# A change to a kernel

A Trainium2 kernel in raw Bass. Each change is traced through the code before it is run; then its result is given, and at the end why.

## The inputs

From the reference program:

~~~python
kernel_name = 'mk_xattn_ffn_d1_seqx_r8_776fa1'
_drawn_inputs = setup_inputs
def setup_inputs(seed: int=0):
    np.random.seed(seed)
    _w = jnp.asarray
    def _rec_inputs():
        import jax
        import jax.numpy as jnp
        _rk = jax.random.key(seed)
        x = 7.22e-05 + 1 * jax.random.normal(jax.random.fold_in(_rk, 1), (16, 128, 256), jnp.float32)
        _lenS = 128 - jax.random.randint(jax.random.fold_in(_rk, 7), (16,), 0, max(1, 128 // 4) + 1, jnp.int32)
        _lenS2 = 128 - jax.random.randint(jax.random.fold_in(_rk, 8), (16,), 0, max(1, 128 // 4) + 1, jnp.int32)
        _ctx_512P = jax.random.normal(jax.random.fold_in(_rk, 11), (16, 16, 64), jnp.float32)
        _ctx_512c = jax.random.dirichlet(jax.random.fold_in(_rk, 511), 0.3 * jnp.ones((16,), jnp.float32), (16, 128))
        _ctx_512t = jnp.einsum('bsk,bkd->bsd', _ctx_512c, _ctx_512P)
        _ctx_512t = _ctx_512t * jax.lax.rsqrt(jnp.mean(jnp.square(_ctx_512t)) + 1e-12) * 0.953939
        ctx_512 = -0.000514642 + 1.00011 * (_ctx_512t + 0.3 * jax.random.normal(jax.random.fold_in(_rk, 611), (16, 128, 64), jnp.float32))
        return (x, ctx_512)
    x, ctx_512 = _rec_inputs()
    def _L0_xattn_setup():
        import jax, jax.numpy as jnp
        import numpy as np
        import math
        NUM_Q_HEADS = 32
        NUM_KV_HEADS = 8
        key = jax.random.key(seed)
        k1, k2, k3 = jax.random.split(key, 3)
        B, S, E = (2, 256, 256)
        kv_E = NUM_KV_HEADS * (E // NUM_Q_HEADS)
        q = jax.random.normal(k1, (B, S, E), dtype=jnp.float32)
        k = jax.random.normal(k2, (B, S, kv_E), dtype=jnp.float32)
        v = jax.random.normal(k3, (B, S, kv_E), dtype=jnp.float32)
        return {'q': q, 'k': k, 'v': v}
    _L0_xattn_all = _L0_xattn_setup()
    _L0_xattn_in = {k: v for k, v in _L0_xattn_all.items() if k in ()}
    del _L0_xattn_all
    def _L0_ffn_setup():
        import jax, jax.numpy as jnp
        import numpy as np
        NUM_ACT = 2
        key = jax.random.key(seed)
        k1, k2, k3, k4, k5 = jax.random.split(key, 5)
        B, S, D, I, E = (4, 64, 256, 512, 8)
        x = jax.random.normal(k1, (B, S, D), dtype=jnp.float32)
        gate_w = jax.random.normal(k2, (E, D), dtype=jnp.float32) * 0.02
        w1 = jax.random.normal(k3, (E, I, D), dtype=jnp.float32) * 0.02
        w2 = jax.random.normal(k4, (E, D, I), dtype=jnp.float32) * 0.02
        w3 = jax.random.normal(k5, (E, I, D), dtype=jnp.float32) * 0.02
        return {'x': x, 'gate_w': gate_w, 'w1': w1, 'w2': w2, 'w3': w3}
    _L0_ffn_all = _L0_ffn_setup()
    _L0_ffn_in = {k: v for k, v in _L0_ffn_all.items() if k in ('gate_w', 'w1', 'w2', 'w3')}
    del _L0_ffn_all
    return {'x': x, 'ctx_512': ctx_512, 'L0_ffn_gate_w': _L0_ffn_in['gate_w'], 'L0_ffn_w1': _L0_ffn_in['w1'], 'L0_ffn_w2': _L0_ffn_in['w2'], 'L0_ffn_w3': _L0_ffn_in['w3']}
def setup_inputs(seed=0):
    import zlib
    import numpy as np
    out = dict(_drawn_inputs(seed))
    spreads = {}
    factors = {'L0_ffn_gate_w': 5.254, 'L0_ffn_w1': 4.615, 'L0_ffn_w2': 4.568, 'L0_ffn_w3': 4.567}
    for name, (base, spread) in spreads.items():
        noise = np.random.default_rng([zlib.crc32(name.encode()), seed]).standard_normal(out[name].shape)
        drawn = base * np.exp(spread * noise) if base else spread * noise
        out[name] = jnp.asarray(drawn.astype(out[name].dtype))
    for name, factor in factors.items():
        out[name] = (out[name] * factor).astype(out[name].dtype)
    return out
~~~

## The kernel

This version passes the check below. Parts that the changes do not touch are left out, as marked.

~~~python
from contextlib import ExitStack
import concourse.bass as bass
from concourse import mybir
from concourse.bass import IndirectOffsetOnAxis
ALU = mybir.AluOpType
ACT = mybir.ActivationFunctionType
AX = mybir.AxisListType
F32 = mybir.dt.float32
BF16 = mybir.dt.bfloat16
F32R = mybir.dt.float32r
I32 = mybir.dt.int32
U32 = mybir.dt.uint32
P = 128
B, D, KV, G, HD = 16, 256, 8, 4, 8
H = KV * G
T = B * P
E, F, TOPK = 8, 512, 2
KC, FC = D // P, F // P
# ... lines 19 to 24 left out
QUAD = 4
STRIP = P // QUAD
# ... lines 27 to 39 stand in the diff
def constants():
    import numpy as np
# ... lines 42 to 51 left out
def build(nc, x, kT, v, gateT, w1T, w3T, w2T, cf, ci, out):
# ... lines 53 to 55 left out
    with ExitStack() as ctx:
# ... lines 57 to 59 left out
        def sb1(name, shape, dt=F32):
            return attention.enter_context(nc.sbuf_tensor(name, shape, dt))
        def sem(name):
            return ctx.enter_context(nc.semaphore(name))
        def sems(name, n):
            return [sem(f"{name}{i}") for i in range(n)]
        w2 = sb("w2", [P, E * FC * D])
        gate = sb("gate", [P, KC, E])
        cst = sb("cst", [P, C_END])
        tok_id = sb("tok_id", [P, B + 1], I32)
        ident = cst[:, C_ID:C_ID + P]
        identb = sb("identb", [P, P], BF16)
        trib = sb("trib", [P, P], BF16)
        onesb = sb("onesb", [P, P], BF16)
# ... lines 74 to 94 left out
        kst = sb1("kst", [P, KR, KV * P], BF16)
# ... lines 96 to 108 left out
        x2 = sb1("x2", [P, 2, D])
        stat1 = sb1("stat1", [P, B, 6])
        mv1 = sb1("mv1", [P, B, 2])
        rs1 = sb1("rs1", [P, 5, B])
# ... lines 113 to 119 stand in the diff
        topi = sb1("topi", [P, 2, 8], U32)
        topf = sb1("topf", [P, 2, TOPK])
        hot = sb1("hot", [P, 2, TOPK, E])
        hotb = sb1("hotb", [P, 2, E], BF16)
        seen = sb1("seen", [P, 2, E], BF16)
        dlt = sb1("dlt", [P, 3, 2])
# ... lines 126 to 130 left out
        whi = sb("whi", [P, 2, E * KC * F], F32R)
# ... lines 132 to 139 left out
        bank = [ctx.enter_context(nc.psum_tensor(f"bank{i}", [P, 512], F32)) for i in range(8)]
# ... lines 141 to 143 left out
        ps_a, ps_b = bank[6], bank[7]
        ps_h1, ps_h3 = bank[0:2], bank[2:4]
        ps_g, ps_y, ps_x = bank[4], bank[5], bank[6]
        in_id, in_small, in_k = sem("in_id"), sem("in_small"), sem("in_k")
        in_w13, in_w2 = sems("in_w13", 2), sem("in_w2")
        in_x, in_res, in_v = sems("in_x", XR), sems("in_res", 2), sems("in_v", VR)
# ... lines 150 to 173 stand in the diff
        ROUTE, POS, DST, TABLE = 9, 3, 1, 14
        R_LG, R_TOP, R_DLT, R_IDX, R_IDF, R_HOT = 1, 3, 4, 6, 7, 8
# ... lines 176 to 183 stand in the diff
        ROLLED = (NT - FIRST - 1) // RING
        def tile_loop(engine, tile):
# ... lines 186 to 203 left out
        def _(sp):
            def load_x(b):
                if b >= XR:
                    sp.wait_ge(norm1, b - XR + 1)
                sp.dma_start(xin[:, b % XR, :], x[b * P:(b + 1) * P, :]).then_inc(in_x[b % XR], 16)
# ... lines 209 to 232 left out
            def write_q(b):
                sp.wait_ge(q_last, b + 1)
                sp.dma_start(qparts_d[b].rearrange("c j p s -> p (c j) s"),
                             qp[:, b % 2].rearrange("p c j s -> p (c j) s"))\
                    .then_inc(qparts_out[b % 2], 16)
            def stack_q(b):
# ... lines 239 to 247 left out
            def lay_neg(b):
                sp.wait_ge(negT_read, b + 1)
                if b >= QR:
                    sp.wait_ge(e_ready, 8 * (b - QR + 1))
# ... lines 252 to 259 stand in the diff
                    sp.wait_ge(in_w13[n % 2], 16 * (n // 2))
                sp.dma_start(w13[:, w, c:c + E * KC * F // W_PIECES],
                             (w1T, w3T)[w][:, c:c + E * KC * F // W_PIECES]).then_inc(in_w13[n % 2], 16)
# ... lines 263 to 266 left out
            for b in range(4):
                load_x(b)
            store_k(0, 1, 0, 3)
            store_k(1, 3, 3, 2)
# ... lines 271 to 285 stand in the diff
                    load_w13(2 * i)
                    load_w13(2 * i + 1)
                elif 4 <= i < 12:
# ... lines 289 to 302 stand in the diff
            pad_experts(sp, 0)
            sp.wait_ge(table, TABLE)
            def load_tile(j, u, r4):
# ... lines 306 to 312 stand in the diff
                    sp.wait_ge(xT_ready, j - RING + 1)
# ... lines 314 to 317 left out
        def _(pool):
# ... lines 319 to 324 left out
            def add_res(b):
                pool.wait_ge(y_step, 2 * b + 2)
                pool.wait_ge(in_res[b % 2], 16 * (b // 2 + 1))
                if b >= 2:
                    pool.wait_ge(x2_out[b % 2], 16 * (b // 2))
# ... lines 330 to 358 stand in the diff
                def then(ins):
                    n[0] += 1
                    ins.then_inc(done, 1)
                    pool.wait_ge(done, n[0])
                for _ in range(2):
# ... lines 364 to 366 left out
                    then(pool.tensor_tensor(f, f, h, ALU.mult))
                    then(pool.tensor_scalar(f, f, 15 / 8, None, ALU.add))
                    then(pool.tensor_tensor(y, y, f, ALU.mult))
                then(pool.tensor_tensor(nm, mv[:, lo:hi, 0], y, ALU.mult))
# ... lines 371 to 380 stand in the diff
                    pool.wait_ge(qparts_out[b % 2], 16 * (b // 2))
# ... lines 382 to 414 stand in the diff
            def add_out(j, r4):
                pool.wait_ge(y2_read, j + 1)
                pool.wait_ge(meta_done, j + 1)
                pool.indirect_dma_start(
                    out, IndirectOffsetOnAxis(ap=meta[:, r4, 0:1].bitcast(I32), axis=0),
                    ys[:, r4, :], None, compute_op=ALU.add).then_inc(added[r4], 16)
                pool.wait_ge(added[r4], ring_count(j, r4) + 16)
            for j in range(NT):
                add_out(j, j % RING)
# ... lines 424 to 435 stand in the diff
            def score_group(b, g):
                if g == 0:
                    pe.wait_ge(qst_in[b % QR], 16 * len(RUNS) * (b // QR + 1))
                    pe.wait_ge(kst_in[b % KR], 16 * (b // KR + 1))
# ... lines 440 to 449 left out
            def neg_transpose(b, ranked):
# ... lines 451 to 470 left out
            def pv(b, r):
# ... lines 472 to 481 left out
            def y_transpose(b, routed):
# ... lines 483 to 485 left out
                if routed >= 0:
                    pe.wait_ge(route, ROUTE * routed + R_LG)
                for g in range(G):
# ... lines 489 to 558 stand in the diff
                if not known_below(j, 1):
                    pe.wait_ge(xhi_done, j)
                    pe.wait_ge(xlo_done, j)
                for c in range(KC):
# ... lines 563 to 608 left out
        def _(act):
# ... lines 610 to 623 left out
            def q_part1(b):
                act.wait_ge(qT_ready, b + 1)
                if b >= 2:
                    act.wait_ge(qparts_out[b % 2], 16 * (b // 2))
                act.activation(qp[:, b % 2, :, 0, :], ps_a[:, 0:D].rearrange("p (c s) -> p c s", c=KC), ACT.Copy).then_inc(q_part, 1)
            def q_part2(b):
                act.wait_ge(q_res, b + 1)
                act.activation(qp[:, b % 2, :, 1, :], qres[:, :, :], ACT.Copy).then_inc(q_part, 1)
            def copy_oT(b):
                act.wait_ge(pv_done, ROUNDS * (b + 1))
                if b >= 1:
# ... lines 635 to 644 stand in the diff
                if b >= 2:
                    act.wait_ge(neg_in[(b - 2) % QR], 16 * ((b - 2) // QR + 1))
# ... lines 647 to 653 stand in the diff
                if r >= QR:
                    act.wait_ge(pv_done, ROUNDS * B)
                elif r >= 0:
                    act.wait_ge(e_ready, 8 * (max(b for b in range(B) if b % QR == r) + 1))
# ... lines 658 to 721 stand in the diff
                if not known_below(j, 2):
                    act.wait_ge(h3_ready, j - 1)
                act.activation(xhi[:, u, :], ps_x[:, 0:D], ACT.Copy).then_inc(xhi_done, 1)
# ... lines 725 to 748 left out
        def _(dve):
# ... lines 750 to 753 left out
            def stats1(b):
                dve.wait_ge(in_x[b % XR], 16 * (b // XR + 1))
                stats(b, xin[:, b % XR, :], stat1[:, b, :], mv1[:, b, :], ln1)
            def stats2(b):
                dve.wait_ge(x2_ready, b + 1)
                stats(b, x2[:, b % 2, :], stat2[:, b, :], mv2[:, b, :], ln2)
            def guess(rs, mv, lo, hi, n, done):
                dve.tensor_scalar(rs[:, 0, lo:hi], mv[:, lo:hi, 1], EPS, None, ALU.add).then_inc(done, 1)
                dve.wait_ge(done, 2 * n + 1)
                dve.tensor_scalar(rs[:, 1, lo:hi].bitcast(I32), rs[:, 0, lo:hi].bitcast(I32), -0.5,
                                  float(0x5F3759DF), ALU.mult, ALU.add).then_inc(done, 1)
            def guess_rows(n):
# ... lines 766 to 777 stand in the diff
                    dve.wait_ge(done, n[0])
                for _ in range(2):
                    then(dve.tensor_tensor(h, y, y, ALU.mult))
                    then(dve.tensor_tensor(h, h, v, ALU.mult))
# ... lines 782 to 785 left out
            def q_residual1(b):
                dve.wait_ge(q_part, 2 * b + 1)
                if b >= 1:
                    dve.wait_ge(q_last, b)
                dve.tensor_tensor(qres[:, :, :], ps_a[:, 0:D].rearrange("p (c s) -> p c s", c=KC),
                                  qp[:, b % 2, :, 0, :], ALU.subtract).then_inc(q_res, 1)
            def maxima(b, g):
                dve.wait_ge(s_ready, 8 * b + g + 1)
                dve.tensor_reduce(negm[:, b % 2, g * G:(g + 1) * G],
                                  ps_s[(8 * b + g) % 3][:, :].rearrange("p (h t) -> p h t", h=G), AX.X, ALU.max,
                                  negate=True).then_inc(max_done, 1)
# ... lines 797 to 811 left out
            def normalise(b, k):
# ... lines 813 to 824 left out
            def read_logits(p):
                n = ROUTE * p
                dve.wait_ge(lg_ready, p + 1)
                dve.tensor_copy(lg[:, :, :].rearrange("p u e -> p (u e)"), ps_b[:, 0:2 * E]).then_inc(route, 1)
                dve.wait_ge(route, n + R_LG)
                dve.max(top[:, 0, :], lg[:, 0, :]).then_inc(route, 1)
                dve.max(top[:, 1, :], lg[:, 1, :]).then_inc(route, 1)
            def choose(p):
# ... lines 833 to 841 left out
            def mark(p):
                n = ROUTE * p
                dve.wait_ge(route, n + R_IDF)
                if p >= 1:
                    dve.wait_ge(pos_step, POS * (p - 1) + 2)
                dve.tensor_tensor(hot[:, :, :, :].rearrange("p u k e -> p (u k) e"),
                                  cst[:, None, C_IOTA:C_IOTA + E].broadcast_to((P, 2 * TOPK, E)),
                                  topf[:, :, :].rearrange("p u k -> p (u k)")[:, :, None]
# ... lines 850 to 872 stand in the diff
                dve.tensor_tensor(dst[:, :], ps_b[:, 0:E], cst[:, C_BASE:C_BASE + E], ALU.add).then_inc(table, DST)
            def place(p):
                n = POS * p
                dve.wait_ge(rank_ready, p + 1)
                dve.tensor_tensor(pos[:, :, :], ps_a[:, 0:2 * E].rearrange("p (u e) -> p u e", u=2),
                                  cst[:, None, C_BASE:C_BASE + E].broadcast_to((P, 2, E)), ALU.add)\
                    .then_inc(pos_step, 1)
                dve.wait_ge(pos_step, n + 1)
                dve.tensor_tensor(posk[:, :, :, :], hot[:, :, :, :],
# ... lines 882 to 963 stand in the diff
                ins.then_inc(table, 1)
# ... lines 965 to 975 left out
            link(dve.tensor_reduce(tx[:, :], gn[:, :, :], AX.X, ALU.add))
            link(dve.tensor_tensor(tx[:, :], tiles, tx[:, :], ALU.subtract))
            link(dve.tensor_scalar(ta[:, :], te[:, :], float(REGION), None, ALU.mult))
# ... lines 979 to 985 stand in the diff
                if not known_below(j, RING):
                    dve.wait_ge(added[r4], ring_count(j, r4))
                dve.tensor_copy(meta[:, r4, :], xs[:, r4, D:D + 2]).then_inc(meta_done, 1)
# ... lines 989 to 1015 left out
def kernel(x, ctx_512, L0_ffn_gate_w, L0_ffn_w1, L0_ffn_w2, L0_ffn_w3):
# ... lines 1017 to 1023 left out
    def lay_values(c):
        strips = np.zeros((T, KV, STRIP), np.float32)
        for k, kv in enumerate(KV_AT):
            first = k // QUAD * HALF
# ... lines 1028 to 1050 left out
~~~

## The check

Each version is built for the chip and then run in the instruction-level simulator with its race detector on. The run must end, and the outputs must be finite and agree with the reference within bounds. A version can fail by a data race, a semaphore race, a deadlock, NaN or inf, wrong values, a read of memory that it has not written, or a refusal by the build. The simulator fills memory that was never written with NaN and refuses most reads of bytes that still belong to an earlier tile. The race detector takes semaphore waits and drains, with what follows from them, as order. Queue order serves between TensorE's matmuls and transposes, except in the row-tile case below; on another engine it does not order a compute instruction's write after an earlier compute instruction's read, whatever the distance. It also counts as data races, when nothing orders them, two engines on one PSUM bank and 32-partition quadrant, reads included; two matmuls from different row tiles of one tiling mode into one bank and quadrant; and two Pool instructions in which different Q7 cores both read or both write the same 16 partitions, the cores being counted from each operand's start partition. A wait on an engine's compute instruction covers its earlier compute instructions. Most reads of SBUF or PSUM bytes last written under another tensor's name are refused, padding included.

## Change 1, to the kernel above

~~~diff
--- before.py
+++ after.py
@@ -27,13 +27,17 @@
 ROUNDS = KV // QUAD
 HALF = STRIP // ROUNDS
 KV_AT = [2 * (k % QUAD) + k // QUAD for k in range(KV)]
-XR, KR, VR, QR = 8, 4, 3, 3
-PAIRS = B // 2
+XR, KR, VR, QR = 8, 4, 3, 4
 GROUPS = [(0, 1), (1, 4), (4, 8), (8, 12), (12, 16)]
+UNITS = [(b, b + 2) for b in range(0, B - 2, 2)] + [(B - 2, B - 1), (B - 1, B)]
+LAST = len(UNITS) - 1
+def rows_gone(p):
+    return sum(16 * TOPK * (hi - lo) for lo, hi in UNITS[p % 2:p + 1:2])
+PAIR_OF_ONES = 1 + 0x3F80 / 2 ** 23
 FILL = (1, 0, 1, 1, 1, 0, 1, 1)
 REGION = T + P
 RW = D + 2
-SPLIT, EARLY = 512, 11
+SPLIT, EARLY, BY_POOL = 512, 5, 8
 NT = (TOPK * T + E * (P - 1)) // P
 RING = 4
 C_ID, C_TRI, C_ONE, C_IOTA, C_BASE, C_TILE, C_END = 0, 128, 256, 384, 392, 400, 400 + NT
@@ -113,7 +117,7 @@
         stat2 = sb1("stat2", [P, B, 6])
         mv2 = sb1("mv2", [P, B, 2])
         rs2 = sb1("rs2", [P, 5, B])
-        rows = sb1("rows", [P, 2, TOPK, RW])
+        rows = sb1("rows", [P, 4, TOPK, RW])
         xn2T = sb1("xn2T", [P, 2, KC, P])
         lg = sb1("lg", [P, 2, E])
         top = sb1("top", [P, 2, 8])
@@ -150,24 +154,24 @@
         kstack_out, kst_in = sem("kstack_out"), sems("kst_in", KR)
         qparts_out, qst_in = sems("qparts_out", 2), sems("qst_in", QR)
         neg_in = sems("neg_in", QR)
-        x2_out, rows_out = sems("x2_out", 2), sem("rows_out")
+        x2_out, rows_out = sems("x2_out", 2), sems("rows_out", 2)
         pad_row, pads_out = sem("pad_row"), sem("pads_out")
         const_b, k_split, q_zero = sem("const_b"), sem("k_split"), sem("q_zero")
         ln1, ln2, guess1, guess2 = sem("ln1"), sem("ln2"), sem("guess1"), sem("guess2")
-        root0, root1, root2 = sem("root0"), sem("root1"), sem("root2")
+        root0, root1, root2, root3 = sem("root0"), sem("root1"), sem("root2"), sem("root3")
         norm1, norm2, q_last = sem("norm1"), sem("norm2"), sem("q_last")
         qT_ready, q_part, q_res = sem("qT_ready"), sem("q_part"), sem("q_res")
         s_ready, max_done = sem("s_ready"), sem("max_done")
         neg_step, negT_ready, negT_read = sem("neg_step"), sem("negT_ready"), sem("negT_read")
         e_ready, exp_done, pv_done = sem("e_ready"), sem("exp_done"), sem("pv_done")
         oT_read, y_ready, y_step = sem("oT_read"), sem("y_ready"), sem("y_step")
-        x2_ready, row_copied, tok_put = sem("x2_ready"), sem("row_copied"), sem("tok_put")
+        x2_ready, row_copied, tok_put = sem("x2_ready"), sems("row_copied", 3), sem("tok_put")
         xT2_ready, xT2_read, lg_ready, route = sem("xT2_ready"), sem("xT2_read"), sem("lg_ready"), sem("route")
         w_exp, w_step = sem("w_exp"), sem("w_step")
         seen_ready, rank_ready, pos_step = sem("seen_ready"), sem("rank_ready"), sem("pos_step")
         cnt_ready, table = sem("cnt_ready"), sem("table")
         xs_in = sems("xs_in", RING)
-        hi_done, lo_early, lo_late = sem("hi_done"), sem("lo_early"), sem("lo_late")
+        hi_done, lo_pool, lo_late = sem("hi_done"), sem("lo_pool"), sem("lo_late")
         xT_ready, xhi_done, xlo_done, h1_ready, h3_ready = sem("xT_ready"), sem("xhi_done"), sem("xlo_done"), sem("h1_ready"), sem("h3_ready")
         sil_done, g_done, gT_ready, gT_read = sem("sil_done"), sem("g_done"), sem("gT_ready"), sem("gT_read")
         y2_ready, y2_read, meta_done, added = sem("y2_ready"), sem("y2_read"), sem("meta_done"), sems("added", RING)
@@ -176,8 +180,7 @@
         ROOT0, ROOT = 11, 14
         W_PIECES = 8
         N_SPLIT = 2 * E * KC * F // SPLIT
-        HI_ORDER = [*range(EARLY), *range(EARLY + 4, EARLY + 12), *range(EARLY, EARLY + 4), *range(EARLY + 12, N_SPLIT)]
-        LATE = N_SPLIT - EARLY
+        LATE = N_SPLIT - BY_POOL
         def split_column(m):
             return m // (N_SPLIT // 2), (m % (N_SPLIT // 2)) * SPLIT
         FIRST = RING + 1
@@ -252,8 +255,10 @@
                 sp.dma_start(qst[NEG_ROW:P, b % QR, :, :],
                              negT[:, b % 2, :]).then_inc(neg_in[b % QR], 16)
             def copy_rows(p):
-                sp.wait_ge(norm2, 2 * p + 2)
-                sp.dma_start(rows[:, :, 1, 0:D], rows[:, :, 0, 0:D]).then_inc(row_copied, 16)
+                lo, hi = UNITS[p]
+                sp.wait_ge(norm2, hi)
+                first, last = lo % 4, lo % 4 + hi - lo
+                sp.dma_start(rows[:, first:last, 1, 0:D], rows[:, first:last, 0, 0:D]).then_inc(row_copied[p % 3], 16)
             def load_w13(n):
                 w, c = n // W_PIECES, n % W_PIECES * (E * KC * F // W_PIECES)
                 if n >= 2:
@@ -271,15 +276,17 @@
             store_k(2, 4, 5, 1)
             for b in range(4, XR):
                 load_x(b)
-            for i in range(-3, B + 2):
-                if 0 <= i + 2 < B:
-                    stack_q(i + 2)
-                if i + 3 < B:
+            write_q(0)
+            load_x(XR)
+            for i in range(-3, B + 1):
+                if 0 <= i + 3 < B:
+                    stack_q(i + 3)
+                if 0 <= i + 3 < B:
                     load_k(i + 3)
-                if i + XR + 3 < B:
-                    load_x(i + XR + 3)
                 if 0 <= i + 1 < B:
                     load_v(i + 1)
+                if 0 <= i + 1 < B:
+                    lay_neg(i + 1)
                 if 0 <= i < B:
                     load_res(i)
                 if 0 <= i < 4:
@@ -289,14 +296,16 @@
                     load_w13(i + 4)
                 if 4 <= i < 4 + W_PIECES:
                     load_w2(i - 4)
-                if i % 2 == 1 and i >= 3:
+                if i + XR + 4 < B:
+                    load_x(i + XR + 4)
+                if i + 4 < B:
+                    write_q(i + 4)
+                if i % 2 == 1 and 3 <= i < B:
                     copy_rows((i - 3) // 2)
-                if 0 <= i + 3 < B:
-                    write_q(i + 3)
-                if 0 <= i + 1 < B:
-                    lay_neg(i + 1)
                 if 0 <= i - 1 < B:
                     store_x2(i - 1)
+            copy_rows(LAST - 1)
+            copy_rows(LAST)
             sp.wait_ge(pad_row, 3)
             sp.dma_start(out[T:T + P, :], pad[:, 0:D]).then_inc(pads_out, 16)
             sp.dma_start(slots_d[E * REGION:E * REGION + P, :], pad[:, :]).then_inc(pads_out, 16)
@@ -306,7 +315,8 @@
                 r = sp.value_load(row0[0:1, bass.ds(j, 1)], min_val=0, max_val=E * REGION)
                 if known_below(j, 1):
                     sp.wait_ge(pads_out, 16 * (E + 2))
-                    sp.wait_ge(rows_out, 64 * PAIRS)
+                    for p in (LAST - 1, LAST):
+                        sp.wait_ge(rows_out[p % 2], rows_gone(p))
                     for v_ in range(2):
                         sp.wait_ge(x2_out[v_], 16 * B // 2)
                 if not known_below(j, RING):
@@ -330,29 +340,31 @@
                     pool.wait_ge(norm2, b - 1)
                 pool.tensor_tensor(x2[:, b % 2, :], att[:, :], xres[:, b % 2, :], ALU.add).then_inc(x2_ready, 1)
             def put_tokens(p):
-                if p >= 1:
-                    pool.wait_ge(rows_out, 64 * p)
-                pool.tensor_copy(rows[:, :, :, D:D + 1].rearrange("p u k o -> p u (k o)").bitcast(I32),
-                                 tok_id[:, 2 * p:2 * p + 2, None].broadcast_to((P, 2, TOPK))).then_inc(tok_put, 1)
+                lo, hi = UNITS[p]
+                if 2 <= p < LAST:
+                    pool.wait_ge(rows_out[p % 2], rows_gone(p - 2))
+                held = rows[:, lo % 4:lo % 4 + hi - lo, :, D:D + 1].rearrange("p u k o -> p u (k o)")
+                pool.tensor_copy(held.bitcast(I32), tok_id[:, lo:hi, None].broadcast_to((P, hi - lo, TOPK)))\
+                    .then_inc(tok_put, 1)
             def add_seen(p):
                 pool.wait_ge(route, ROUTE * (p + 1))
                 if p >= 1:
                     pool.wait_ge(rank_ready, p)
-                pool.wait_ge(seen_ready, 2 * p + 1)
-                pool.tensor_tensor(seen[:, (p + 1) % 2, :], seen[:, p % 2, :], hotb[:, 0, :], ALU.add)\
-                    .then_inc(seen_ready, 1)
-                pool.wait_ge(seen_ready, 2 * p + 2)
-                pool.tensor_tensor(seen[:, (p + 1) % 2, :], seen[:, (p + 1) % 2, :], hotb[:, 1, :], ALU.add)\
-                    .then_inc(seen_ready, 1)
+                lo, hi = UNITS[p]
+                for b in range(lo, hi):
+                    pool.wait_ge(seen_ready, b + 1)
+                    pool.tensor_tensor(seen[:, (p + 1) % 2, :], seen[:, (p + (b > lo)) % 2, :], hotb[:, b - lo, :],
+                                       ALU.add).then_inc(seen_ready, 1)
             def scatter(p):
+                lo, hi = UNITS[p]
                 pool.wait_ge(pos_step, POS * (p + 1))
-                pool.wait_ge(row_copied, 16 * (p + 1))
+                pool.wait_ge(row_copied[p % 3], 16 * (p // 3 + 1))
                 pool.wait_ge(w_step, 3 * (p + 1))
                 pool.wait_ge(tok_put, p + 1)
-                for n in range(2 * TOPK):
+                for n in range((hi - lo) * TOPK):
                     pool.indirect_dma_start(
                         slots_d, IndirectOffsetOnAxis(ap=slot[:, p % 2, n:n + 1], axis=0),
-                        rows[:, n // TOPK, n % TOPK, :], None).then_inc(rows_out, 16)
+                        rows[:, lo % 4 + n // TOPK, n % TOPK, :], None).then_inc(rows_out[p % 2], 16)
             def root(rs, mv, lo, hi, n, done):
                 v, y, h, f, nm = (rs[:, c, lo:hi] for c in range(5))
                 n = [ROOT * n]
@@ -371,10 +383,10 @@
                 then(pool.tensor_scalar(nm, nm, -1.0, None, ALU.mult))
             def root_rows(n):
                 pool.wait_ge(guess1, 2 * (n + 1))
-                root(rs1, mv1, *GROUPS[n], n - 1, root1)
-            def root_pair(p):
+                root(rs1, mv1, *GROUPS[n], n - 2, root1)
+            def root_unit(p):
                 pool.wait_ge(guess2, 2 * (p + 1))
-                root(rs2, mv2, 2 * p, 2 * p + 2, p, root2)
+                root(rs2, mv2, *UNITS[p], p, root2)
             def q_residual2(b):
                 pool.wait_ge(q_part, 2 * b + 2)
                 if b >= 2:
@@ -382,33 +394,43 @@
                 pool.tensor_tensor(qp[:, b % 2, :, 2, :], qres[:, :, :], qp[:, b % 2, :, 1, :], ALU.subtract)\
                     .then_inc(q_last, 1)
             def split_lo(n):
-                w, c = split_column(HI_ORDER[n])
+                w, c = split_column(n)
                 pool.wait_ge(hi_done, n + 1)
                 pool.tensor_tensor(wlo[:, w, c:c + SPLIT], w13[:, w, c:c + SPLIT],
-                                   whi[:, w, c:c + SPLIT], ALU.subtract).then_inc(lo_early, 1)
-            root_rows(1)
+                                   whi[:, w, c:c + SPLIT], ALU.subtract).then_inc(lo_pool, 1)
+            q_residual2(0)
+            q_residual2(1)
+            root_rows(2)
             pool.wait_ge(pad_row, 1)
             pool.wait_ge(in_small, 32)
             pool.tensor_copy(pad[:, D:D + 1].bitcast(I32), tok_id[:, B:B + 1]).then_inc(pad_row, 2)
-            for i in range(-3, B + 3):
-                if i == -3:
-                    q_residual2(0)
-                    root_rows(2)
-                if i % 2 == 1 and 3 <= i < B + 2:
-                    root_pair((i - 3) // 2)
+            for i in range(-2, B):
+                if i % 2 == 1 and i >= 3:
+                    root_unit((i - 3) // 2)
                     put_tokens((i - 3) // 2)
-                if i == 2 or i == 6:
-                    root_rows(3 + i // 6)
-                if 1 <= i <= EARLY:
-                    split_lo(i - 1)
-                if -3 < i and i + 3 < B:
-                    q_residual2(i + 3)
-                if i % 2 == 0 and 4 <= i < B + 2:
+                if i == 1 or i == 5:
+                    root_rows(3 + i // 5)
+                if 3 <= i < 3 + EARLY:
+                    split_lo(i - 3)
+                if i >= B - 3:
+                    split_lo(EARLY + i - B + 3)
+                if i + 4 < B:
+                    q_residual2(i + 4)
+                if i % 2 == 0 and i >= 4:
                     add_seen((i - 4) // 2)
                 if 0 <= i - 1 < B:
                     add_res(i - 1)
                 if i % 2 == 0 and i >= 4:
                     scatter((i - 4) // 2)
+            root_unit(LAST - 1)
+            put_tokens(LAST - 1)
+            add_seen(LAST - 2)
+            add_res(B - 1)
+            scatter(LAST - 2)
+            put_tokens(LAST)
+            add_seen(LAST - 1)
+            scatter(LAST - 1)
+            scatter(LAST)
             pool.wait_ge(pads_out, 16 * (E + 2))
             for u in range(2):
                 pool.wait_ge(x2_out[u], 16 * B // 2)
@@ -424,12 +446,14 @@
         @block.tensor
         def _(pe):
             pe.wait_ge(in_id, 16)
-            def q_transpose(b):
+            def q_transpose(b, ranked):
                 pe.wait_ge(norm1, b + 1)
                 if b >= 3:
                     pe.wait_ge(negT_read, b - 2)
                 elif b >= 1:
                     pe.wait_ge(q_res, b)
+                if ranked >= 0:
+                    pe.wait_ge(pos_step, POS * ranked + 1)
                 for c in range(KC):
                     m = pe.transpose(ps_a[:, c * P:(c + 1) * P], xn1[:, b % 2, c * P:(c + 1) * P], ident)
                 m.then_inc(qT_ready, 1)
@@ -489,70 +513,84 @@
                     m = pe.transpose(ps_b[:, g * P:(g + 1) * P], oT[:, g * P:(g + 1) * P], ident)
                 m.then_inc(y_ready, 1)
             def x2_transpose(p, shown):
-                pe.wait_ge(norm2, 2 * p + 2)
+                lo, hi = UNITS[p]
+                pe.wait_ge(norm2, hi)
                 pe.wait_ge(y_step, 2 * shown + 2)
-                for u in range(2):
+                if p == LAST:
+                    pe.wait_ge(route, ROUTE * (p - 1) + R_LG)
+                for b in range(lo, hi):
                     for c in range(KC):
-                        m = pe.transpose(ps_b[:, (u * KC + c) * P:(u * KC + c + 1) * P],
-                                         rows[:, u, 0, c * P:(c + 1) * P], ident)
+                        m = pe.transpose(ps_b[:, ((b - lo) * KC + c) * P:((b - lo) * KC + c + 1) * P],
+                                         rows[:, b % 4, 0, c * P:(c + 1) * P], ident)
                 m.then_inc(xT2_ready, 1)
             def logits(p):
                 pe.wait_ge(xT2_read, p + 1)
                 if p == 0:
                     pe.wait_ge(in_small, 32)
-                for u in range(2):
+                lo, hi = UNITS[p]
+                for u in range(hi - lo):
                     for c in range(KC):
                         m = pe.matmul(ps_b[:, u * E:(u + 1) * E], xn2T[:, u, c, :], gate[:, c, :],
                                       start=(c == 0), stop=(c == KC - 1))
                 m.then_inc(lg_ready, 1)
             def ranks(p, turned, negated):
+                lo, hi = UNITS[p]
                 pe.wait_ge(route, ROUTE * (p + 1))
-                pe.wait_ge(seen_ready, 2 * p + 1)
+                pe.wait_ge(seen_ready, lo + 1)
                 if turned >= 0:
                     pe.wait_ge(q_res, turned + 1)
                 if negated >= 0:
                     pe.wait_ge(negT_read, negated + 1)
                 if p >= 1:
                     pe.wait_ge(pos_step, POS * (p - 1) + 1)
-                pe.matmul(ps_a[:, 0:E], trib[:, :], hotb[:, 0, :], start=True, stop=False)
-                pe.matmul(ps_a[:, 0:E], onesb[:, :], seen[:, p % 2, :], start=False, stop=True)
-                pe.matmul(ps_a[:, E:2 * E], trib[:, :], hotb[:, 1, :], start=True, stop=False)
-                pe.matmul(ps_a[:, E:2 * E], onesb[:, :], hotb[:, 0, :], start=False, stop=False)
-                pe.matmul(ps_a[:, E:2 * E], onesb[:, :], seen[:, p % 2, :], start=False, stop=True)\
-                    .then_inc(rank_ready, 1)
-            for i in range(-3, B + 1):
+                for u in range(hi - lo):
+                    held = ps_a[:, u * E:(u + 1) * E]
+                    pe.matmul(held, trib[:, :], hotb[:, u, :], start=True, stop=False)
+                    if u == 1:
+                        pe.matmul(held, onesb[:, :], hotb[:, 0, :], start=False, stop=False)
+                    m = pe.matmul(held, onesb[:, :], seen[:, p % 2, :], start=False, stop=True)
+                m.then_inc(rank_ready, 1)
+            for b in range(3):
+                q_transpose(b, -1)
+            for i in range(-2, B):
+                unit = (i - 4) // 2 if i % 2 == 0 else -1
                 for k in range(KV):
                     if 0 <= i < B:
                         e_products(i, k)
-                    if k == 0 and 0 <= i + 3 < B:
-                        q_transpose(i + 3)
-                    if k < 4 and 0 <= i + 1 < B:
-                        score_group(i + 1, k + 4)
-                    if k >= 4 and 0 <= i + 2 < B:
-                        score_group(i + 2, k - 4)
+                    if k == 0 and unit >= 0:
+                        logits(unit)
+                    if 0 <= i + 2 < B:
+                        score_group(i + 2, k)
                     if k == 1 and 0 <= i - 1 < B:
                         pv(i - 1, 1)
+                    if k == 1 and 0 <= i + 1 < B:
+                        neg_transpose(i + 1, (i - 5) // 2 if i % 2 == 1 else -1)
+                    if k == 2 and 3 <= i + 4 < B:
+                        q_transpose(i + 4, -1)
                     if k == 3 and 0 <= i - 1 < B:
-                        y_transpose(i - 1, (i - 4) // 2 if i % 2 == 0 else -1)
-                    if k == 4 and i % 2 == 0 and i >= 4:
-                        ranks((i - 4) // 2, min(i + 3, B - 1), i if i + 3 >= B and i < B else -1)
+                        y_transpose(i - 1, unit)
                     if k == 5 and 0 <= i < B:
                         pv(i, 0)
-                    if k == 5 and 0 <= i + 1 < B:
-                        neg_transpose(i + 1, (i - 4) // 2 if i % 2 == 0 else -1)
+                    if k == 6 and unit >= 0:
+                        ranks(unit, min(i + 4, B - 1), min(i + 1, B - 1))
                     if k == 6 and i % 2 == 1 and i >= 3:
                         x2_transpose((i - 3) // 2, i - 1)
-                    if k == 7 and i % 2 == 1 and i >= 3:
-                        logits((i - 3) // 2)
-            x2_transpose(PAIRS - 1, B - 1)
-            logits(PAIRS - 1)
-            ranks(PAIRS - 1, -1, -1)
-            for n, held in enumerate((seen[:, (PAIRS - 1) % 2, :], hotb[:, 0, :], hotb[:, 1, :])):
-                m = pe.matmul(ps_b[:, 0:E], onesb[:, :], held, start=(n == 0), stop=(n == 2))
+            logits(LAST - 2)
+            pv(B - 1, 1)
+            y_transpose(B - 1, LAST - 2)
+            ranks(LAST - 2, -1, -1)
+            x2_transpose(LAST - 1, B - 1)
+            logits(LAST - 1)
+            ranks(LAST - 1, -1, -1)
+            x2_transpose(LAST, B - 1)
+            logits(LAST)
+            ranks(LAST, -1, -1)
+            for n, held in enumerate((seen[:, LAST % 2, :], hotb[:, 0, :])):
+                m = pe.matmul(ps_b[:, 0:E], onesb[:, :], held, start=(n == 0), stop=(n == 1))
             m.then_inc(cnt_ready, 1)
             pe.wait_ge(table, TABLE)
             pe.wait_ge(in_w2, 16 * W_PIECES)
-            pe.wait_ge(lo_early, EARLY)
+            pe.wait_ge(lo_pool, BY_POOL)
             pe.wait_ge(lo_late, LATE)
             def tile_transpose(j, r4):
                 pe.wait_ge(xs_in[r4], ring_count(j, r4) + 16)
@@ -635,10 +673,11 @@
                     act.wait_ge(y_ready, b)
                 act.activation(oT[:, :], ps_o[:, :], ACT.Copy).then_inc(oT_read, 1)
             def copy_x2T(p):
+                n = (UNITS[p][1] - UNITS[p][0]) * D
                 act.wait_ge(xT2_ready, p + 1)
                 if p >= 1:
                     act.wait_ge(lg_ready, p)
-                act.activation(xn2T[:, :, :, :].rearrange("p u c s -> p (u c s)"), ps_b[:, :], ACT.Copy)\
+                act.activation(xn2T[:, :, :, :].rearrange("p u c s -> p (u c s)")[:, 0:n], ps_b[:, 0:n], ACT.Copy)\
                     .then_inc(xT2_read, 1)
             def copy_negT(b):
                 act.wait_ge(negT_ready, b + 1)
@@ -647,7 +686,7 @@
                 act.activation(negT[:, b % 2, :], ps_a[0:3 * H, 0:P // 2].bitcast(BF16), ACT.Copy)\
                     .then_inc(negT_read, 1)
             def split_hi(n):
-                m = HI_ORDER[n]
+                m = n
                 w, c = split_column(m)
                 piece, r = m // 2, (m - EARLY) // 4
                 act.wait_ge(in_w13[piece % 2], 16 * (piece // 2 + 1))
@@ -658,64 +697,79 @@
                 act.activation(whi[:, w, c:c + SPLIT], w13[:, w, c:c + SPLIT], ACT.Copy).then_inc(hi_done, 1)
             def normal1(b):
                 n = [lo <= b < hi for lo, hi in GROUPS].index(True)
-                if n == 0:
-                    act.wait_ge(root0, ROOT0)
+                if n < 2:
+                    act.wait_ge(root0, ROOT0 * (n + 1))
                 else:
-                    act.wait_ge(root1, ROOT * n)
+                    act.wait_ge(root1, ROOT * (n - 1))
                 if b >= 2:
                     act.wait_ge(qT_ready, b - 1)
                 act.activation(xn1[:, b % 2, :].rearrange("p (c d h) -> p c h d", c=KC, d=HD),
                                xin[:, b % XR, :].rearrange("p (c h d) -> p c h d", c=KC, d=HD),
                                ACT.Identity, scale=rs1[:, 1, b:b + 1], bias=rs1[:, 4, b:b + 1]).then_inc(norm1, 1)
             def normal2(b):
-                p = b // 2
-                act.wait_ge(root2, ROOT * (p + 1))
-                if p >= 1:
-                    act.wait_ge(rows_out, 64 * p)
-                    act.wait_ge(xT2_ready, p)
-                act.activation(rows[:, b % 2, 0, 0:D], x2[:, b % 2, :], ACT.Identity, scale=rs2[:, 1, b:b + 1],
+                p = min(b // 2, B // 2 - 1 + b % 2)
+                if b == B - 1:
+                    act.wait_ge(root3, ROOT0)
+                else:
+                    act.wait_ge(root2, ROOT * (p + 1))
+                if 2 <= p < LAST:
+                    act.wait_ge(rows_out[p % 2], rows_gone(p - 2))
+                    act.wait_ge(xT2_ready, p - 1)
+                act.activation(rows[:, b % 4, 0, 0:D], x2[:, b % 2, :], ACT.Identity, scale=rs2[:, 1, b:b + 1],
                                bias=rs2[:, 4, b:b + 1]).then_inc(norm2, 1)
             def weight_exp(p):
                 act.wait_ge(route, ROUTE * p + R_DLT)
                 if p >= 1:
                     act.wait_ge(w_step, 3 * p)
-                act.activation(dlt[:, 1, :], dlt[:, 0, :], ACT.Exp).then_inc(w_exp, 1)
+                n = UNITS[p][1] - UNITS[p][0]
+                act.activation(dlt[:, 1, 0:n], dlt[:, 0, 0:n], ACT.Exp).then_inc(w_exp, 1)
             normal1(0)
-            late = [*range(EARLY, N_SPLIT)]
-            for i in range(-3, B + 1):
+            q_part1(0)
+            q_part2(0)
+            normal1(1)
+            q_part1(1)
+            q_part2(1)
+            normal1(2)
+            todo = [*range(EARLY, N_SPLIT)]
+            for i in range(-2, B):
                 for k in range(KV):
                     if 0 <= i < B:
                         exps(i, k)
-                    if k == 0 and 1 <= i <= EARLY:
-                        split_hi(i - 1)
-                    if k == 1 and 0 <= i + 3 < B:
-                        q_part1(i + 3)
+                    if k == 0 and 2 <= i < 2 + EARLY:
+                        split_hi(i - 2)
+                    if k == 2 and 0 <= i + 1 < B:
+                        copy_negT(i + 1)
                     if k == 2 and 0 <= i - 1 < B:
                         copy_oT(i - 1)
-                    if k == 2 and i % 2 == 0 and i >= 4:
+                    if k == 3 and i + 4 < B:
+                        q_part1(i + 4)
+                    if k == 3 and i % 2 == 0 and i >= 4:
                         weight_exp((i - 4) // 2)
-                    if k == 3 and 0 <= i + 3 < B:
-                        q_part2(i + 3)
                     if k in (3, 4) and i % 2 == 1 and i >= 3:
                         normal2(i - 3 + k - 3)
-                    if k == 5 and 0 <= i + 1 < B:
-                        copy_negT(i + 1)
-                    if k == 6 and 0 <= i + 4 < B:
-                        normal1(i + 4)
+                    if k == 5 and i + 4 < B:
+                        q_part2(i + 4)
+                    if k == 6 and i + 5 < B:
+                        normal1(i + 5)
                     if k == 7 and i % 2 == 1 and i >= 3:
                         copy_x2T((i - 3) // 2)
-                    if k >= 2 and i == B and late:
-                        split_hi(late.pop(0))
-            for _ in range(6):
-                split_hi(late.pop(0))
+                    if k % 2 == 1 and i >= B - 3:
+                        split_hi(todo.pop(0))
+            copy_oT(B - 1)
+            weight_exp(LAST - 2)
             normal2(B - 2)
+            split_hi(todo.pop(0))
+            copy_x2T(LAST - 1)
+            for _ in range(4):
+                split_hi(todo.pop(0))
+            weight_exp(LAST - 1)
             normal2(B - 1)
-            split_hi(late.pop(0))
-            copy_x2T(PAIRS - 1)
-            split_hi(late.pop(0))
-            split_hi(late.pop(0))
-            weight_exp(PAIRS - 1)
-            for n in late:
+            split_hi(todo.pop(0))
+            copy_x2T(LAST)
+            split_hi(todo.pop(0))
+            split_hi(todo.pop(0))
+            weight_exp(LAST)
+            for n in todo:
                 split_hi(n)
             def copy_xhi(j, u):
                 act.wait_ge(xT_ready, j + 1)
@@ -766,12 +820,13 @@
                 lo, hi = GROUPS[n]
                 dve.wait_ge(ln1, 2 * hi)
                 guess(rs1, mv1, lo, hi, n, guess1)
-            def guess_pair(p):
-                dve.wait_ge(ln2, 4 * (p + 1))
-                guess(rs2, mv2, 2 * p, 2 * p + 2, p, guess2)
-            def root(rs, mv, lo, hi, done):
+            def guess_unit(p):
+                lo, hi = UNITS[p]
+                dve.wait_ge(ln2, 2 * hi)
+                guess(rs2, mv2, lo, hi, p, guess2)
+            def root(rs, mv, lo, hi, first, done):
                 v, y, h, f, nm = (rs[:, c, lo:hi] for c in range(5))
-                n = [0]
+                n = [first]
                 def then(ins):
                     n[0] += 1
                     ins.then_inc(done, 1)
@@ -850,23 +905,25 @@
                                   .broadcast_to((P, 2 * TOPK, E)), ALU.is_equal).then_inc(route, 1)
                 dve.wait_ge(route, n + R_HOT)
                 if p >= 1:
-                    dve.wait_ge(seen_ready, 2 * p + 1)
+                    dve.wait_ge(seen_ready, UNITS[p][0] + 1)
                     dve.wait_ge(rank_ready, p)
                 dve.tensor_tensor(hotb[:, :, :], hot[:, :, 0, :], hot[:, :, 1, :], ALU.add).then_inc(route, 1)
             def split_lo(n):
-                w, c = split_column(HI_ORDER[n])
+                w, c = split_column(n)
                 dve.wait_ge(hi_done, n + 1)
                 dve.tensor_tensor(wlo[:, w, c:c + SPLIT], w13[:, w, c:c + SPLIT],
                                   whi[:, w, c:c + SPLIT], ALU.subtract).then_inc(lo_late, 1)
             def weigh(p):
+                lo, hi = UNITS[p]
+                held = rows[:, lo % 4:lo % 4 + hi - lo]
                 dve.wait_ge(w_exp, p + 1)
-                if p >= 1:
-                    dve.wait_ge(rows_out, 64 * p)
-                dve.tensor_scalar(dlt[:, 2, :], dlt[:, 1, :], 1.0, None, ALU.add).then_inc(w_step, 1)
+                if 2 <= p < LAST:
+                    dve.wait_ge(rows_out[p % 2], rows_gone(p - 2))
+                dve.tensor_scalar(dlt[:, 2, 0:hi - lo], dlt[:, 1, 0:hi - lo], 1.0, None, ALU.add).then_inc(w_step, 1)
                 dve.wait_ge(w_step, 3 * p + 1)
-                dve.reciprocal(rows[:, :, 0, D + 1], dlt[:, 2, :]).then_inc(w_step, 1)
+                dve.reciprocal(held[:, :, 0, D + 1], dlt[:, 2, 0:hi - lo]).then_inc(w_step, 1)
                 dve.wait_ge(w_step, 3 * p + 2)
-                dve.tensor_tensor(rows[:, :, 1, D + 1], dlt[:, 1, :], rows[:, :, 0, D + 1], ALU.mult)\
+                dve.tensor_tensor(held[:, :, 1, D + 1], dlt[:, 1, 0:hi - lo], held[:, :, 0, D + 1], ALU.mult)\
                     .then_inc(w_step, 1)
             def pad_rows():
                 dve.wait_ge(cnt_ready, 1)
@@ -882,82 +939,107 @@
                                   pos[:, :, None, :].broadcast_to((P, 2, TOPK, E)), ALU.mult).then_inc(pos_step, 1)
                 dve.wait_ge(pos_step, n + 2)
                 if p >= 2:
-                    dve.wait_ge(rows_out, 64 * (p - 1))
+                    dve.wait_ge(rows_out[p % 2], rows_gone(p - 2))
                 with nc.allow_low_precision(reason="slot numbers are whole and below 2**24"):
                     dve.tensor_reduce(slot[:, p % 2, :], posk[:, :, :, :].rearrange("p u k e -> p (u k) e"),
                                       AX.X, ALU.add).then_inc(pos_step, 1)
             dve.memset(onesb[:, :], 1.0).then_inc(const_b, 1)
-            dve.memset(kst[:, :, :], 1.0).then_inc(const_b, 1)
+            dve.memset(kst[:, :, :].rearrange("p r n -> p (r n)").bitcast(F32), PAIR_OF_ONES).then_inc(const_b, 1)
             stats1(0)
             guess_rows(0)
             dve.wait_ge(guess1, 2)
-            root(rs1, mv1, 0, 1, root0)
+            root(rs1, mv1, 0, 1, 0, root0)
             dve.wait_ge(k_split, 1)
             dve.tensor_tensor(kres, kin, kp[:, 0, :], ALU.subtract).then_inc(k_split, 1)
+            dve.wait_ge(in_id, 16)
+            dve.tensor_copy(identb[:, :], ident).then_inc(const_b, 1)
+            dve.tensor_copy(trib[:, :], cst[:, C_TRI:C_TRI + P]).then_inc(const_b, 1)
             for b in range(1, 4):
                 stats1(b)
             dve.wait_ge(k_split, 3)
             dve.tensor_tensor(kp[:, 2, :], kres, kp[:, 1, :], ALU.subtract).then_inc(k_split, 1)
             guess_rows(1)
-            dve.wait_ge(in_id, 16)
-            dve.tensor_copy(identb[:, :], ident).then_inc(const_b, 1)
-            dve.tensor_copy(trib[:, :], cst[:, C_TRI:C_TRI + P]).then_inc(const_b, 1)
             q_residual1(0)
+            dve.wait_ge(guess1, 4)
+            root(rs1, mv1, 1, 4, ROOT0, root0)
+            q_residual1(1)
             for b in range(4, 8):
                 stats1(b)
             guess_rows(2)
-            for i in range(-3, B + 1):
-                even = i % 2 == 0 and i >= 4
+            for i in range(-2, B):
+                unit = (i - 4) // 2 if i % 2 == 0 else -1
                 if 0 <= i + 1 < B:
-                    maxima(i + 1, 4)
-                if even:
-                    read_logits((i - 4) // 2)
-                if 0 <= i + 1 < B:
-                    maxima(i + 1, 5)
-                if even:
-                    choose((i - 4) // 2)
-                if -1 <= i and i + 9 < B:
-                    stats1(i + 9)
-                if 0 <= i + 1 < B:
-                    maxima(i + 1, 6)
-                if 0 < i + 3 < B:
-                    q_residual1(i + 3)
-                if even:
-                    mark((i - 4) // 2)
-                if 0 <= i + 1 < B:
-                    maxima(i + 1, 7)
                     for k in range(4):
                         neg_split(i + 1, k)
+                if 0 <= i + 2 < B:
+                    maxima(i + 2, 0)
+                if unit >= 0:
+                    read_logits(unit)
+                if 0 <= i + 2 < B:
+                    maxima(i + 2, 1)
+                if unit >= 0:
+                    choose(unit)
+                if 0 <= i + 2 < B:
+                    maxima(i + 2, 2)
+                if unit >= 0:
+                    mark(unit)
+                if -2 <= i and i + 10 < B:
+                    stats1(i + 10)
+                if 0 <= i + 2 < B:
+                    maxima(i + 2, 3)
+                if 2 <= i + 4 < B:
+                    q_residual1(i + 4)
                 if 0 <= i - 1 < B:
                     normalise(i - 1, 0)
                 if 0 <= i + 2 < B:
-                    maxima(i + 2, 0)
+                    maxima(i + 2, 4)
                 if 0 <= i - 1 < B:
                     normalise(i - 1, 1)
-                if even:
-                    weigh((i - 4) // 2)
+                if unit >= 0:
+                    weigh(unit)
                 if 0 <= i + 2 < B:
-                    maxima(i + 2, 1)
-                if even:
-                    place((i - 4) // 2)
-                if i == 2 or i == 6:
-                    guess_rows(3 + i // 6)
+                    maxima(i + 2, 5)
+                if i == 1 or i == 5:
+                    guess_rows(3 + i // 5)
                 if 0 <= i + 2 < B:
-                    maxima(i + 2, 2)
+                    maxima(i + 2, 6)
                 if 0 <= i - 1 < B:
                     stats2(i - 1)
                 if i % 2 == 0 and i >= 2:
-                    guess_pair((i - 2) // 2)
+                    guess_unit((i - 2) // 2)
+                if i == B - 1:
+                    guess_unit(LAST - 1)
+                if unit >= 0:
+                    place(unit)
                 if 0 <= i + 2 < B:
-                    maxima(i + 2, 3)
-            for n in range(EARLY, EARLY + 7):
-                split_lo(n)
-            read_logits(PAIRS - 1)
-            choose(PAIRS - 1)
-            mark(PAIRS - 1)
+                    maxima(i + 2, 7)
+                if i >= B - 2:
+                    for n in range(4 * (i - B + 2), 4 * (i - B + 3)):
+                        split_lo(BY_POOL + n)
+            read_logits(LAST - 2)
+            choose(LAST - 2)
+            mark(LAST - 2)
+            normalise(B - 1, 0)
+            normalise(B - 1, 1)
+            weigh(LAST - 2)
+            place(LAST - 2)
+            stats2(B - 1)
+            guess_unit(LAST)
+            dve.wait_ge(guess2, 2 * LAST + 2)
+            root(rs2, mv2, B - 1, B, 0, root3)
+            read_logits(LAST - 1)
+            choose(LAST - 1)
+            mark(LAST - 1)
+            weigh(LAST - 1)
+            place(LAST - 1)
+            split_lo(BY_POOL + 8)
+            split_lo(BY_POOL + 9)
+            read_logits(LAST)
+            choose(LAST)
+            mark(LAST)
             pad_rows()
-            place(PAIRS - 1)
-            weigh(PAIRS - 1)
+            place(LAST)
+            weigh(LAST)
             step = [DST]
             def link(ins):
                 step[0] += 1
@@ -979,7 +1061,7 @@
             link(dve.scalar_tensor_tensor(ta[:, :], tx[:, :], float(P), ta[:, :], ALU.mult, ALU.add))
             link(dve.tensor_scalar(row0[:, :], ta[:, :], float(E * REGION), None, ALU.min))
             link(dve.tensor_scalar(texp[:, :], te[:, :], float(E - 1), None, ALU.min))
-            for n in range(EARLY + 7, N_SPLIT):
+            for n in range(BY_POOL + 10, N_SPLIT):
                 split_lo(n)
             def copy_meta(j, r4):
                 dve.wait_ge(xs_in[r4], ring_count(j, r4) + 16)
~~~

### Trace

1. Hunks in order.
- Constants: `QR` 3→4, `UNITS`, `LAST`, `rows_gone`, `EARLY` 11→5, `BY_POOL` 8.
- `rows` gets four slots.
- Semaphores: `rows_out` ×2, `row_copied` ×3, new `root3`, `lo_pool`. `HI_ORDER` goes.
- SP: loop order, `copy_rows` by unit, tail waits.
- Pool: `put_tokens`, `add_seen`, `scatter`, `root_unit`, `split_lo`, new tail.
- PE: new places for `q_transpose`, `neg_transpose`, `ranks`, `logits` on `ps_a`/`ps_b`, and a new tail.
- ACT: `copy_x2T`, `normal1`, `normal2`, `weight_exp`, split order.
- DVE: kst memset through F32, prologue, loop, tail.

2. Units. `range(0, 14, 2)` gives seven pairs, (0,2) to (12,14), then (14,15), (15,16); `LAST`=8. `rows_gone`: p=0 64, 1 64, 4 192, 5 192, 6 256, 7 224, 8 288. Slots from `lo % 4`: even pairs 0,1; odd pairs 2,3; unit 7 slot 2; unit 8 slot 3.

3. Does unit 8 overwrite slot 3 too early? Its last user is unit 5. In `normal2(15)`, `p = min(7, 8)` = 7, not 8, so it waits `rows_out[1]` >= 192 and `xT2_ready` >= 6. That covers unit 5's scatters and transposes. `put_tokens(8)` and `weigh(8)` skip the wait, but Pool and DVE each met the same 192 for unit 7. `copy_rows(8)` waits `norm2` 16, which follows ACT's wait. The reuse is ordered.

4. Can in-flight DMAs fill a `rows_out` count? Scatter p increments `rows_out[p % 2]` only after rows of p are written, which needs `rows_gone(p-2)`, the full earlier total. Unit 8 shares parity with 6: `place(8)` waits 256 before slot numbers exist. `row_copied[p % 3]`: p=6 needs 48 from 0,3,6; p=7 from 1,4,7; p=8 from 2,5,8. Counts agree.

5. Seen chain. `add_seen` waits `b + 1`, giving `lo + 1` at each unit. Unit 7 waits 15 and writes `seen[0]` from `seen[1]`, count 16. `ranks(8)` and `mark(8)` wait 16. The final count adds `seen[:, 0]` and `hotb[:, 0]`, which is complete for 16 blocks.

6. One-block units read stale halves: `read_logits` copies `ps_b[:, 0:2 * E]`, and `place` reads `ps_a[:, 0:2 * E]`. Columns E:2E of `ps_b` hold x2 transposes; those of `ps_a` hold `ranks(6)`. Both are written and finite. `scatter` takes `(hi - lo) * TOPK` columns only, so the idle half never leaves.

7. `ps_a` on PE. Iteration i: k=1 `neg_transpose(i+1)`, k=2 `q_transpose(i+4)`, k=6 `ranks`. The last q transpose before `neg_transpose(i+1)` is i+3, as before, so its omitted wait meets the same number. `q_transpose(b)` waits `negT_read` b-2 = i+2, exactly the transpose before it. `ranks` waits `q_res` i+5 and `negT_read` i+2. After ranks at i=4, i=5 passes ranked 0. At i=14 ranks(5) waits `negT_read` 16; ranks(6) waits `pos_step` for 5. No pair is left open.

8. `ps_b`. `logits(unit)` at k=0 waits `xT2_read`; `y_transpose` at k=3 waits `R_LG`; `x2_transpose(p, i-1)` waits `y_step` 2i. In the tail `x2_transpose(8)` waits `ROUTE*7 + R_LG`. The count matmuls follow `ranks(8)`, which waited for all of route 8. Ordered.

9. Prologue as a possible cycle. ACT: q parts of 0 need `q_residual1(0)`; `normal1(1)` needs `root0` 22. DVE issues q_residual1(0), then root with first=11 up to 22, then q_residual1(1), which needs `q_last` 1, and Pool gives that from `q_part` 2. PE `q_transpose(1)` needs `q_res` 1, (2) needs 2. SP `write_q(0)` needs `q_last` 1 and `load_x(8)` norm1 1. It advances. At i=-2, `maxima(0, ...)` needs `stack_q(0)`, issued at SP i=-3.

10. Middle trip, i=5. `stack_q(8)` reuses the slot of 4, whose e products ended at i=4. `write_q(9)` needs Pool `q_residual2(9)`, ACT `q_part2(9)` at k=5, DVE `q_residual1(9)`, PE k=2 after `normal1(9)` at i=4. Pool `root_unit(1)` needs DVE's guess at i=4. `guess_rows(4)` needs stats1(15), DVE i=5, with load_x(15) at SP i=3. `split_lo(2)` needs `hi_done` 3 from ACT i=4. It flows.

11. End. ACT i=13 splits 5..8, so Pool's 5,6,7 and DVE's 8..11 at i=14 (hi_done 12) are met by ACT i=14 k=5. DVE 12..15 need 16, from ACT i=15 k=5. Then add_seen(6) needs `mark(6)`; add_res(15) needs normalise(15), before DVE's weigh(6); `normal2(14)` needs `root_unit(7)`; `x2_transpose(7)` needs norm2 15; `normal2(15)` needs `root3` 11. `scatter(7)` needs copy_rows(7), which SP issues after store_x2(15). No circle. Lo totals: Pool 8; DVE 8+2+14 = 24 = `LATE`.

12. `PAIR_OF_ONES`: fraction 0x3F80 beneath 1.0 is 0x3F803F80, two bf16 ones, exact in fp32. The Trainium skill allows VectorE fp32 writes in SBUF.

13. Does `whi` overwrite live attention memory? Chunks are 2 KiB and `(m - EARLY) // 4` maps four chunks to one qst slot, 8 KiB. Growth is 8192 + 4128 = 12320 B against 6 chunks, 12288 B, off the lead: net 32 B if the lead is sized by `EARLY`. Chunks 5..20 then cover slots 0..3, each waiting on its last block (r=0: e_ready 104; r=3: 128). Chunks 21..31 wait for `pv_done` and reach 22 KiB past qst where 18 KiB were reached before. What lies there, kst aside, stands in omitted lines; no fault is printed.

14. Weighing. No certain fault appears. The riskiest new access is `normal2(15)` writing rows slot 3 without its own unit's wait; `act.wait_ge(rows_out[p % 2], rows_gone(p - 2))` with p=7 closes it. What remains open is the unseen layout under `whi` chunks 21 and up, where a race would show. The forecast is a pass.

Verdict before the run: it passes the check (chance of passing: 77 in 100).

### Result

The version passed the check. It also gave the right result on a Trainium2 chip.

## Why change 1 passed

A near version failed with a semaphore race:

~~~text
SemaphoreRace: SP (I-409) increments semaphore 169:row_copied from 112 to 128 and is not ordered after Pool (I-1307)'s wait for it >= 112, which can be met by SP (I-403) (incremented it to 112) and also by this update: on hardware the wait may pass after either.
~~~

From that version to this one:

~~~diff
--- before.py
+++ after.py
@@ -166,5 +166,5 @@
         e_ready, exp_done, pv_done = sem("e_ready"), sem("exp_done"), sem("pv_done")
         oT_read, y_ready, y_step = sem("oT_read"), sem("y_ready"), sem("y_step")
-        x2_ready, row_copied, tok_put = sem("x2_ready"), sem("row_copied"), sem("tok_put")
+        x2_ready, row_copied, tok_put = sem("x2_ready"), sems("row_copied", 3), sem("tok_put")
         xT2_ready, xT2_read, lg_ready, route = sem("xT2_ready"), sem("xT2_read"), sem("lg_ready"), sem("route")
         w_exp, w_step = sem("w_exp"), sem("w_step")
@@ -259,5 +259,5 @@
                 sp.wait_ge(norm2, hi)
                 first, last = lo % 4, lo % 4 + hi - lo
-                sp.dma_start(rows[:, first:last, 1, 0:D], rows[:, first:last, 0, 0:D]).then_inc(row_copied, 16)
+                sp.dma_start(rows[:, first:last, 1, 0:D], rows[:, first:last, 0, 0:D]).then_inc(row_copied[p % 3], 16)
             def load_w13(n):
                 w, c = n // W_PIECES, n % W_PIECES * (E * KC * F // W_PIECES)
@@ -359,5 +359,5 @@
                 lo, hi = UNITS[p]
                 pool.wait_ge(pos_step, POS * (p + 1))
-                pool.wait_ge(row_copied, 16 * (p + 1))
+                pool.wait_ge(row_copied[p % 3], 16 * (p // 3 + 1))
                 pool.wait_ge(w_step, 3 * (p + 1))
                 pool.wait_ge(tok_put, p + 1)
~~~

The copies into the second half of `rows` are DMAs that can be in flight together, and `scatter(p)` must wait for its own copy. In the tail Pool runs `root_unit(LAST - 1)` before `scatter(LAST - 2)`. So `root2`, then `normal2(14)`, then norm2 15 can release `copy_rows(7)` before Pool reaches or passes the wait in `scatter(6)`.

With one `row_copied` that wait is 16*7 = 112, and `copy_rows(7)`, the eighth copy, takes the count from 112 to 128, ordered neither after that wait nor after the increments it counts. These are the values in the message. The rule comes from the message, and the Trainium skill's DMA page gives the hardware reason: a DMA runs on up to 16 engines that finish independently, and the semaphore counts them, so two in flight on one semaphore can meet a threshold before the first has landed.

`row_copied[p % 3]` puts units 6, 7 and 8 on semaphores 0, 1 and 2. Reuse three units later is ordered: `copy_rows(p + 3)` needs norm2 from ACT, which has passed `act.wait_ge(rows_out[p % 2], rows_gone(p - 2))`. For unit 7 that is 192, so scatter(5), and before it scatter(4), had passed their waits. ACT's same wait covers unit 8 against unit 5.

The trace in hindsight. The forecast was right. Step 4 touched the deciding place but closed `row_copied` only by adding up counts ("Counts agree"). It never asked whether copies 6 and 7 can be in flight together, nor what orders `copy_rows(p + 3)` after the wait in `scatter(p)`. Its reasoning on `rows_out` was complete.

Step 11 noted where `copy_rows(7)` is issued but not that `root_unit(7)` comes before `scatter(6)` on Pool. Step 13 rests on the left-out layout: the qst slot size and the region under `whi` were assumed. The pass settles that doubt for the simulator, and the right result on the chip showed no harm from it in that run.

To carry over. When a tail is reordered so that a later unit's DMA can be released before an earlier unit's wait, check that no two such DMAs share a completion semaphore, unless the later one is ordered after the increments that the wait counts. For a rotation of n semaphores, find the line that orders DMA p+n after the wait for DMA p, or after the increments that this wait counts.
